# A change to a kernel

A Trainium2 kernel in Tile. Each change is traced through the code before it is run; then its result is given, and at the end why.

## The inputs

From the reference program:

~~~python
kernel_name = 'mk_recurrent_d1_jaxref_r8_f6554f'
_drawn_inputs = setup_inputs
def setup_inputs(seed: int=0):
    np.random.seed(seed)
    _w = jnp.asarray
    def _L0_attn_setup():
        import jax, jax.numpy as jnp
        import numpy as np
        B, L, D = (2, 256, 256)
        H, G, E = (16, 4, 128)
        KV = H // G
        OUT = D
        key = jax.random.key(seed)
        ks = jax.random.split(key, 12)
        s_in = 1.0 / np.sqrt(D)
        s_o = 1.0 / np.sqrt(H * E)
        return {'x': jax.random.normal(ks[0], (B, L, D), jnp.float32), 'Wq': jax.random.normal(ks[1], (D, H * E), jnp.float32) * s_in, 'bq': jnp.zeros((H * E,), jnp.float32), 'Wk': jax.random.normal(ks[2], (D, KV * E), jnp.float32) * s_in, 'bk': jnp.zeros((KV * E,), jnp.float32), 'Wv': jax.random.normal(ks[3], (D, KV * E), jnp.float32) * s_in, 'bv': jnp.zeros((KV * E,), jnp.float32), 'Wo': jax.random.normal(ks[4], (H * E, OUT), jnp.float32) * s_o, 'bo': jnp.zeros((OUT,), jnp.float32), 'gamma': jnp.ones((OUT,), jnp.float32), 'beta': jnp.zeros((OUT,), jnp.float32)}
    _L0_attn_in = _L0_attn_setup()
    def _L0_ffn_setup():
        import jax, jax.numpy as jnp
        import numpy as np
        HIDDEN = 256
        INTER = 1024
        BATCH, LOCAL_SEQ = (2, 512)
        key = jax.random.key(seed)
        k1, k2, k3 = jax.random.split(key, 3)
        h_shard = jax.random.normal(k1, (BATCH, LOCAL_SEQ, HIDDEN), dtype=jnp.float32)
        w_gate_up = jax.random.normal(k2, (2 * INTER, HIDDEN), dtype=jnp.float32) * 0.02
        w_down = jax.random.normal(k3, (HIDDEN, INTER), dtype=jnp.float32) * 0.02
        return {'h_shard': h_shard, 'w_gate_up': w_gate_up, 'w_down': w_down}
    _L0_ffn_in = _L0_ffn_setup()
    _d = {'L0_attn_x': _L0_attn_in['x'], 'L0_attn_Wq': _L0_attn_in['Wq'], 'L0_attn_bq': _L0_attn_in['bq'], 'L0_attn_Wk': _L0_attn_in['Wk'], 'L0_attn_bk': _L0_attn_in['bk'], 'L0_attn_Wv': _L0_attn_in['Wv'], 'L0_attn_bv': _L0_attn_in['bv'], 'L0_attn_Wo': _L0_attn_in['Wo'], 'L0_attn_bo': _L0_attn_in['bo'], 'L0_attn_gamma': _L0_attn_in['gamma'], 'L0_attn_beta': _L0_attn_in['beta'], 'L0_ffn_w_gate_up': _L0_ffn_in['w_gate_up'], 'L0_ffn_w_down': _L0_ffn_in['w_down']}
    _x0 = _d['L0_attn_x']
    _d['L0_attn_x'] = jax.random.normal(jax.random.fold_in(jax.random.key(seed), 1), (4, 512, 256), dtype=_x0.dtype)
    del _x0
    return _d
def setup_inputs(seed=0):
    import zlib
    import numpy as np
    out = dict(_drawn_inputs(seed))
    spreads = {'L0_attn_bq': (0.0, 0.8),
     'L0_attn_bk': (0.0, 0.8),
     'L0_attn_bv': (0.0, 0.8),
     'L0_attn_bo': (0.0, 0.8),
     'L0_attn_gamma': (1.0, 0.6),
     'L0_attn_beta': (0.0, 0.8)}
    factors = {'L0_attn_Wq': 8.0,
     'L0_attn_Wk': 8.0,
     'L0_attn_Wv': 8.0,
     'L0_attn_Wo': 8.0,
     'L0_ffn_w_gate_up': 2.798}
    for name, (base, spread) in spreads.items():
        noise = np.random.default_rng([zlib.crc32(name.encode()), seed]).standard_normal(out[name].shape)
        drawn = base * np.exp(spread * noise) if base else spread * noise
        out[name] = jnp.asarray(drawn.astype(out[name].dtype))
    for name, factor in factors.items():
        out[name] = (out[name] * factor).astype(out[name].dtype)
    return out
~~~

## The kernel

This version passes the check below.

~~~python
import math
from contextlib import ExitStack, contextmanager, nullcontext
import concourse.bass as bass
import concourse.tile as tile
from concourse import mybir
from concourse.bass import ds, ts
from concourse.masks import make_identity
from concourse._compat import with_exitstack
F32 = mybir.dt.float32
F32R = mybir.dt.float32r
AF = mybir.ActivationFunctionType
ALU = mybir.AluOpType
PSUM = bass.MemoryType.PSUM
DRAM = bass.MemoryType.DRAM
P = 128
EPS = 1e-5
S = 32
MASK = -1e9
HIGHEST = 3.4028235e38
TUNE = {'a0': 0.119, 'a1': 0.3, 's0': 0.673, 's1': 0.335, 't0': 0.293, 't1': 0.231, 'w0': 0.519, 'w1': 0.5, 'o0': -0.076, 'o1': 0.537, 'gelu_at': (0, 1), 'gelu_pos': 0.0, 'fin_g': 1, 'fin_pos': 0.616, 'gelu_behind': 'ctx', 'qd': (1, 2, 1, 0), 'l0': 0.295, 'l1': 0.095, 'l2': 0.234, 'end': {'tab': -1.229, 'T1': 0.136, 'W1': 0.362, 'T0': 0.1, 'W0': 1.019, 'Ob': 0.072, 'Obs': 0.05, 'O1': 0.6, 'O1s': 0, 'O0': 1.0199999999999998, 'key': 'ctx', 'keyb': 'pT', 'G3': 0.1, 'F3': 0.101, 'Gb': 0.5, 'Fb': 0.65, 'vec': True}}
@with_exitstack
def kernel_body(
    ctx: ExitStack,
    tc: tile.TileContext,
    x: bass.AP,
    wq: bass.AP,
    bqT: bass.AP,
    wk: bass.AP,
    bkT: bass.AP,
    wv: bass.AP,
    bvT: bass.AP,
    wo: bass.AP,
    bo: bass.AP,
    gamma: bass.AP,
    beta: bass.AP,
    wguT: bass.AP,
    wdT: bass.AP,
    out: bass.AP,
):
    nc = tc.nc
    B, L, D = x.shape
    E = bqT.shape[0]
    H = bqT.shape[1]
    KV = bkT.shape[1]
    G = H // KV
    INTER = wdT.shape[0]
    NT = L // P
    ND = D // P
    NI = INTER // P
    assert E == P and L == 512 and KV * E == 512 and G == 4 and ND == 2
    SCALE = 1.0 / math.sqrt(E)
    const = ctx.enter_context(tc.tile_pool(name="const", bufs=1))
    work = ctx.enter_context(tc.tile_pool(name="work", bufs=2))
    psum = ctx.enter_context(tc.tile_pool(name="psum", bufs=2, space=PSUM))
    dram = ctx.enter_context(tc.tile_pool(name="dram", bufs=1, space=DRAM))
    latest = {}
    @contextmanager
    def behind(*keys):
        with ExitStack() as stack:
            for k in keys:
                for ins in latest[k]:
                    stack.enter_context(tc.issue_after(ins.ins))
            yield
    def pair(tag, bufs, name, n=512):
        return work.tile([P, 2, n], F32R, tag=tag, bufs=bufs, name=name)
    def split_psum(dst, src, bias=None):
        hi, lo = dst[:, 0], dst[:, 1]
        if bias is None:
            first = nc.scalar.copy(hi, src)
            second = nc.vector.tensor_tensor(lo, src, hi.bitcast(F32), ALU.subtract)
        else:
            first = nc.scalar.activation(hi, src, AF.Identity, bias=bias)
            second = nc.vector.scalar_tensor_tensor(lo, src, bias, hi.bitcast(F32), ALU.add, ALU.subtract)
        return first, second
    def product(out_ap, lhs, rhs, first, last, **kw):
        nc.tensor.matmul(out_ap, lhs[0], rhs[0], start=first, stop=False, **kw)
        nc.tensor.matmul(out_ap, lhs[0], rhs[1], start=False, stop=False, **kw)
        nc.tensor.matmul(out_ap, lhs[1], rhs[0], start=False, stop=last, **kw)
    mhalf = const.tile([P, NT], F32, name="mhalf")
    nc.gpsimd.memset(mhalf, -0.5)
    warm = const.tile([P, 1], F32, name="warm")
    nc.scalar.activation(warm, mhalf[:, 0:1], AF.Silu)
    def split_sbuf(dst, src, hi_on, lo_on):
        if hi_on is nc.scalar:
            nc.scalar.copy(dst[0], src)
        else:
            hi_on.tensor_scalar(dst[0], src, 1.0, 1.0, ALU.mult, ALU.mult)
        lo_on.tensor_tensor(dst[1], src, dst[0].bitcast(F32), ALU.subtract)
    def load_w(name, views, hi_on=None, lo_on=None):
        st = work.tile([P, 1024], F32, tag="stage", bufs=2, name=f"st_{name}")
        at = 0
        for v in views:
            n = math.prod(v.shape[1:])
            dst = st[:, ds(at, n)]
            if len(v.shape) == 3:
                dst = dst.rearrange("p (a n) -> p a n", a=v.shape[1])
            nc.sync.dma_start(dst, v)
            at += n
        w = work.tile([P, 2, 1024], F32R, tag="w", bufs=10, name=f"w_{name}")
        n = 512
        for k in range(1024 // n):
            split_sbuf(
                (w[:, 0, ts(k, n)], w[:, 1, ts(k, n)]), st[:, ts(k, n)], hi_on or nc.gpsimd, lo_on or nc.gpsimd
            )
        return w
    p_tiles = [const.tile([P, NT, L], F32, name=f"p{k}") for k in range(2)]
    def clear(p, n):
        for t in range(NT - 1):
            nc.gpsimd.memset(p[:, t, ds(n - P + (t + 1) * S, P - (t + 1) * S)], 0.0)
    def load_x(b):
        if b < 2:
            t = work.tile([P, NT, D], F32, tag="xT", bufs=2, name=f"x_{b}")
        else:
            t = p_tiles[0][:, ts(b - 2, 2)].rearrange("p a n -> p (a n)").rearrange("p (t d) -> p t d", d=D)
        if b > 0:
            nc.sync.dma_start(t, x[b].rearrange("(t p) d -> p t d", p=P))
        return t
    gu_v = wguT.rearrange("(c p) (u f) -> c p u f", p=P, u=2)
    wd_v = wdT.rearrange("(f p) n -> p f n", p=P)
    wq_v = wq.rearrange("(c p) (r g e) -> c g p r e", p=P, r=G, g=KV)
    wo_v = wo.rearrange("(r g e) n -> g e r n", r=G, g=KV)
    xs = {0: load_x(0)}
    st_first = work.tile([P, ND, 2, 2, P], F32, tag="stage", bufs=2, name="st_gu0")
    def load_first(f):
        for c in range(ND):
            nc.sync.dma_start(st_first[:, c, :, f], gu_v[c][:, :, ts(f, P)])
    for t in range(0, NT, 2):
        for k in range(2):
            nc.sync.dma_start(xs[0][:, t + k], x[0, ts(t + k, P)])
        load_first(t // 2)
    w_first = work.tile([P, 2, 1024], F32R, tag="w", bufs=10, name="w_gu0")
    def split_first(f, lo_on=None):
        v = w_first.rearrange("p s (c u f n) -> p s c u f n", c=ND, u=2, f=2)
        for c in range(ND):
            split_sbuf((v[:, 0, c, :, f], v[:, 1, c, :, f]), st_first[:, c, :, f], nc.scalar, lo_on or nc.gpsimd)
    ident = const.tile([P, P], F32, name="ident")
    make_identity(nc, ident)
    warm_up = psum.tile([P, P], F32, tag="y0", bufs=1, name="warm_up")
    for _ in range(16):
        nc.tensor.transpose(warm_up, ident, ident)
    mv = const.tile([P, B, NT, 2], F32, name="mv")
    rstd = const.tile([P, B, NT], F32, name="rstd")
    def moments(dst, src, name):
        st = work.tile([P, nc.vector.BN_STATS_DIM], F32, tag="st", bufs=4, name=name)
        nc.vector.bn_stats(st, src)
        nc.vector.bn_aggr(dst, st)
    def inverse_root(dst, var):
        nc.vector.tensor_scalar(dst, var, EPS, 1.0, ALU.add, ALU.mult)
        nc.gpsimd.tensor_tensor(dst, dst, mhalf[:, : dst.shape[1]], ALU.pow)
    def stats(b, t0, t1):
        for t in range(t0, t1):
            moments(mv[:, b, t], xs[b][:, t], f"st_{b}_{t}")
        inverse_root(rstd[:, b, t0:t1], mv[:, b, t0:t1, 1])
    xT_dram = [dram.tile([P, ND, 2, L], F32, tag=f"xT{b}", name=f"xT_dram_{b}") for b in range(B)]
    fin_dram = [dram.tile([P, NT, 3, D], F32, tag=f"fin{b}", name=f"fin_dram_{b}") for b in range(B)]
    def normed(b, t):
        xn = work.tile([P, D], F32, tag="xn", bufs=2, name=f"xn_{b}_{t}")
        nc.vector.tensor_scalar(
            xn, xs[b][:, t], mv[:, b, t, 0:1], rstd[:, b, t : t + 1], ALU.subtract, ALU.mult
        )
        nc.sync.dma_start(fin_dram[b][:, t, 0], xn)
        return xn
    xT = {}
    def transposed(b, t):
        if t == 0:
            xT[b] = [pair("pt", 4, f"xT_{b}_{c}") for c in range(ND)]
        xn = [normed(b, t), normed(b, t + 1)]
        pt = psum.tile([P, ND, 2, P], F32, tag="t", bufs=2, name=f"pxt_{b}_{t}")
        for c in range(ND):
            for k in range(2):
                nc.tensor.transpose(pt[:, c, k], xn[k][:, ts(c, P)], ident)
        for c in range(ND):
            dst = xT[b][c][:, :, ds(t * P, 2 * P)]
            latest["xT"] = split_psum(dst, pt[:, c].rearrange("p k q -> p (k q)"))
        if t + 2 == NT:
            for c in range(ND):
                nc.sync.dma_start(xT_dram[b][:, c], xT[b][c].bitcast(F32))
    def reload(b):
        xT[b] = [pair("xT", 2, f"xT_{b}_{c}_again") for c in range(ND)]
        for c in range(ND):
            nc.sync.dma_start(xT[b][c].bitcast(F32), xT_dram[b][:, c])
    def x_pair(b, c):
        return xT[b][c][:, 0], xT[b][c][:, 1]
    stats(0, 0, 1)
    stats(0, 1, 2)
    stats(0, 2, 3)
    stats(0, 3, 4)
    transposed(0, 0)
    split_first(0)
    transposed(0, 2)
    split_first(1)
    wgu = [w_first]
    mask = const.tile([P, L], F32, name="mask")
    nc.gpsimd.memset(mask, 0.0)
    for r in range(G):
        nc.gpsimd.affine_select(
            out=mask[ts(r, S), ds(L - S, S)],
            in_=mask[ts(r, S), ds(L - S, S)],
            compare_op=ALU.is_ge,
            fill=MASK / SCALE,
            base=0,
            pattern=[[-1, S]],
            channel_multiplier=1,
        )
    for s in range(1, 4):
        with behind("xT"):
            wgu.append(
                load_w(
                    f"gu{s}",
                    [gu_v[c][:, :, ts(s, 256)] for c in range(ND)],
                    nc.scalar,
                    nc.gpsimd if s == 2 else nc.vector,
                )
            )
    for b in range(1, B):
        xs[b] = load_x(b)
    wd = [load_w(f"d{s}", [wd_v[:, ts(s, 4)]]) for s in range(2)]
    bq_sb = const.tile([P, H], F32, name="bq_sb")
    bk_sb = const.tile([P, KV], F32, name="bk_sb")
    bv_sb = const.tile([P, KV], F32, name="bv_sb")
    bo_sb = const.tile([P, D], F32, name="bo_sb")
    gb_sb = work.tile([P, 2, D], F32, tag="q0", bufs=2, name="gb_sb")
    gamma_sb, beta_sb = gb_sb[:, 0], gb_sb[:, 1]
    nc.sync.dma_start(gamma_sb, gamma.partition_broadcast(P))
    nc.sync.dma_start(beta_sb, beta.partition_broadcast(P))
    nc.sync.dma_start(bk_sb, bkT)
    nc.sync.dma_start(bq_sb, bqT)
    nc.sync.dma_start(bv_sb, bvT)
    nc.sync.dma_start(bo_sb, bo.partition_broadcast(P))
    ff_tags = [("s", 2), ("s", 2), ("t", 2), ("t", 2), ("mm", 1), ("c", 1)]
    def h_tiles(b):
        if b % 2 == 0 or b + 1 == B:
            for k in range(2 if b % 2 == 0 else 1):
                t = work.tile([P, G, 2, L], F32R, tag="q", bufs=2, name=f"hq_{b}_{k}")
                yield from (t[:, r] for r in range(G))
        else:
            yield from (pair("k", 4, f"hk_{b}_{k}") for k in range(4))
        if b % 2:
            yield from (pair("v", 5, f"hv_{b}_{k}") for k in range(4))
    n_ff = 0
    places = None
    inner = {}
    def gate_up(b, f):
        nonlocal n_ff, places
        ps = []
        w = wgu[f // 2]
        for u in range(2):
            tags = ff_tags if b + 1 < B else ff_tags[:4]
            tag, bufs = tags[n_ff % len(tags)]
            n_ff += 1
            ps.append(psum.tile([P, L], F32, tag=tag, bufs=bufs, name=f"pg_{b}_{f}_{u}"))
        parts = 2 if (b, f) == (0, 0) else 1
        n = L // parts
        for m in range(parts):
            for u in range(2):
                for c in range(ND):
                    at = c * 512 + u * 256 + (f % 2) * P
                    hi, lo = x_pair(b, c)
                    product(
                        ps[u][:, ts(m, n)],
                        (w[:, 0, ds(at, P)], w[:, 1, ds(at, P)]),
                        (hi[:, ts(m, n)], lo[:, ts(m, n)]),
                        m == 0 and c == 0,
                        c == ND - 1,
                        skip_group_check=parts > 1,
                    )
        h = work.tile([P, L], F32, tag="ctx", bufs=2, name=f"h_{b}_{f}")
        nc.scalar.activation(h, ps[0], AF.Silu)
        nc.vector.tensor_tensor(h, h, ps[1], ALU.mult)
        if f == 0:
            places = h_tiles(b)
        hT = next(places)
        nc.scalar.copy(hT[:, 0], h)
        nc.vector.tensor_tensor(hT[:, 1], h, hT[:, 0].bitcast(F32), ALU.subtract)
        inner[b, f] = hT
    def down(b, t):
        pd = psum.tile([P, D], F32, tag=f"y{t % 2}", bufs=1, name=f"pd_{b}_{t}")
        for f in range(NI):
            hT = inner[b, f][:, :, ts(t, P)]
            w = wd[f // 4][:, :, ts(f % 4, D)]
            product(pd, (hT[:, 0], hT[:, 1]), (w[:, 0], w[:, 1]), f == 0, f == NI - 1)
        g = work.tile([P, 3, D], F32, tag="gate", bufs=2, name=f"gate_{b}_{t}")
        latest.setdefault("gate", []).append(nc.scalar.activation(g[:, 0], pd, AF.Silu))
        eng = nc.gpsimd if b + 1 < B else nc.vector
        eng.tensor_tensor(g[:, 1], g[:, 0], gamma_sb, ALU.mult)
        eng.tensor_tensor(g[:, 2], g[:, 0], beta_sb, ALU.mult)
        eng.tensor_tensor(g[:, 2], g[:, 2], xs[b][:, t], ALU.add)
        nc.sync.dma_start(fin_dram[b][:, t, 1:], g[:, 1:])
    kT, vv, qT, probs, pT, ctxT = {}, {}, {}, {}, {}, {}
    wqs, wos = {}, {}
    q0, k0 = {}, {}
    banks = ["mm", "c"]
    def free_bank():
        banks.append(banks.pop(0))
        return banks[-1]
    def whole(dst, t):
        nc.gpsimd.tensor_tensor(dst, t[:, 0].bitcast(F32), t[:, 1].bitcast(F32), ALU.add)
    def keys(b, g):
        pk = psum.tile([P, L], F32, tag=free_bank(), bufs=1, name=f"pk_{b}_{g}")
        for c in range(ND):
            at = c * 512 + g * E
            product(pk, (wk_sb[:, 0, ds(at, E)], wk_sb[:, 1, ds(at, E)]), x_pair(b, c), c == 0, c == ND - 1)
        k = pair("k", 4, f"kT_{b}_{g}")
        split_psum(k, pk, bk_sb[:, g : g + 1])
        kT[b, g] = k
        k0[b, g] = work.tile([P, P], F32, tag="k0", bufs=2, name=f"k0_{b}_{g}")
        whole(k0[b, g], k[:, :, :P])
    def values(b, t):
        pv = psum.tile([P, KV * E], F32, tag=free_bank(), bufs=1, name=f"pv_{b}_{t}")
        for c in range(ND):
            xp = x_pair(b, c)
            product(
                pv,
                (xp[0][:, ts(t, P)], xp[1][:, ts(t, P)]),
                (wv_sb[:, 0, ts(c, 512)], wv_sb[:, 1, ts(c, 512)]),
                c == 0,
                c == ND - 1,
            )
        v = pair("v", 5, f"v_{b}_{t}")
        split_psum(v, pv)
        vv[b, t] = v
    def queries(b, g, r):
        h = r * KV + g
        pq = psum.tile([P, L], F32, tag=free_bank(), bufs=1, name=f"pq_{b}_{h}")
        w = wqs[g]
        for c in range(ND):
            at = c * 512 + r * E
            product(pq, (w[:, 0, ds(at, E)], w[:, 1, ds(at, E)]), x_pair(b, c), c == 0, c == ND - 1)
        if r == 0:
            qT[b, g] = work.tile([P, 2, L // S, G, S], F32R, tag="q", bufs=2, name=f"qT_{b}_{g}")
            q0[b, g] = work.tile([P, NT, G, S], F32, tag="q0", bufs=2, name=f"q0_{b}_{g}")
        q = qT[b, g][:, :, :, r]
        split_psum(q, pq.rearrange("p (t n) -> p t n", n=S), bq_sb[:, h : h + 1])
        whole(q0[b, g][:, :, r], q[:, :, :NT])
    def scores(b, g, i, t):
        n = (i + 1) * P
        seen = i * P + (t + 1) * S
        k = kT[b, g]
        if t == 0:
            if (b, g, i) in steps[-3:]:
                p = work.tile([P, NT, n], F32, tag="w", bufs=10, name=f"p_{b}_{g}_{i}")
                clear(p, n)
            else:
                p = p_tiles[steps.index((b, g, i)) % 2][:, :, L - n :]
            least = work.tile([P, NT], F32, tag="least", bufs=3, name=f"least_{b}_{g}_{i}")
            total = work.tile([P, NT], F32, tag="total", bufs=3, name=f"total_{b}_{g}_{i}")
            probs[b, g, i] = p, least, total
        p, least, total = probs[b, g, i]
        r = t
        ps = psum.tile([P, L], F32, tag="s", bufs=2, name=f"ps_{b}_{g}_{i}_{t}")
        if i == 0:
            q = q0[b, g][:, t].rearrange("p r n -> p (r n)")
            nc.tensor.matmul(ps[:, :seen], q, k0[b, g][:, :seen], start=True, stop=True)
        else:
            q = qT[b, g][:, :, i * NT + t].rearrange("p s r n -> p s (r n)")
            product(
                ps[:, :seen],
                (q[:, 0], q[:, 1]),
                (k[:, 0, :seen], k[:, 1, :seen]),
                True,
                True,
            )
        pr = p[:, t, :seen]
        nc.vector.tensor_tensor_reduce(
            pr,
            ps[:, :seen],
            mask[:, L - seen :],
            scale=-SCALE,
            scalar=HIGHEST,
            op0=ALU.add,
            op1=ALU.min,
            accum_out=least[:, r : r + 1],
        )
        with behind("gate") if (b, g, i) == (0, 0, 0) else nullcontext():
            exp = nc.scalar.activation(
                pr,
                pr,
                AF.Exp,
                bias=least[:, r : r + 1],
                scale=-1.0,
                accum_out=total[:, r : r + 1],
            )
        if r == 0:
            latest["exp"] = []
        latest["exp"].append(exp)
        if (b, g) == (B - 1, KV - 1):
            latest[f"exp{i}"] = latest["exp"]
        latest["dve"] = [nc.vector.reciprocal(total[:, r : r + 1], total[:, r : r + 1])]
        latest["pool"] = [nc.gpsimd.tensor_scalar(pr, pr, total[:, r : r + 1], 1.0, ALU.mult, ALU.mult)]
    def transposed_probs(b, g, i, j):
        p = probs[b, g, i][0]
        pt = psum.tile([P, G, NT, S], F32, tag="t", bufs=2, name=f"pt_{b}_{g}_{i}_{j}")
        for t in range(NT):
            nc.tensor.transpose(pt[:, :, t], p[:, t, ts(j, P)], ident)
        t = pair("pt", 4, f"pT_{b}_{g}_{i}_{j}")
        latest["pT"] = split_psum(t, pt.rearrange("p r t n -> p (r t n)"))[:1]
        pT[b, g, i, j] = t
    def weighted(b, g, i, j):
        if j == 0:
            tag = "mm" if (b, g, i) == steps[-1] else "c"
            ctxT[b, g, i] = psum.tile([P, G * P], F32, tag=tag, bufs=1, name=f"pc_{b}_{g}_{i}")
        pc = ctxT[b, g, i]
        t = pT.pop((b, g, i, j))
        v = vv[b, j][:, :, ts(g, E)]
        product(pc, (v[:, 0], v[:, 1]), (t[:, 0], t[:, 1]), j == 0, j == i)
        if j == i:
            c = pair("stage" if (b, g, i) == steps[-1] else "ctx", 2, f"ctxT_{b}_{g}_{i}")
            latest["ctx"] = split_psum(c, pc, bv_sb[:, g : g + 1])[:1]
            ctxT[b, g, i] = c
    acc, ys = {}, {}
    mv2 = const.tile([P, B, NT, 2], F32, name="mv2")
    def projected(b, g, i, r):
        first = g == 0 and r == 0 and i < 2
        if first:
            acc[b, i] = psum.tile([P, 2, D], F32, tag=f"y{i}", bufs=1, name=f"py_{b}_{i}")
        py = acc[b, i % 2][:, i // 2]
        c = ctxT[b, g, i]
        product(
            py,
            (c[:, 0, ts(r, P)], c[:, 1, ts(r, P)]),
            (wos[g][:, 0, ts(r, D)], wos[g][:, 1, ts(r, D)]),
            first,
            g == KV - 1 and r == G - 1,
            skip_group_check=True,
        )
        if g == KV - 1 and r == G - 1:
            if b not in ys:
                ys[b] = work.tile([P, NT, D], F32, tag="stage", bufs=2, name=f"y_{b}")
            nc.vector.tensor_tensor(ys[b][:, i], py, bo_sb, ALU.add)
    def activated(b, tiles):
        t0, t1 = min(tiles), max(tiles) + 1
        nc.scalar.activation(ys[b][:, t0:t1], ys[b][:, t0:t1], AF.Gelu)
    fin = {}
    def load_fin(b, t, tag="gate"):
        fin[b, t] = work.tile([P, 3, D], F32, tag=tag, bufs=2, name=f"fin_{b}_{t}")
        nc.sync.dma_start(fin[b, t], fin_dram[b][:, t])
    def finished(b, t, last):
        y = ys[b][:, t]
        f = fin.pop((b, t))
        (nc.vector if last else nc.gpsimd).tensor_tensor(y, y, f[:, 0], ALU.add)
        moments(mv2[:, b, t], y, f"st2_{b}_{t}")
        rs = work.tile([P, 1], F32, tag="rs2", name=f"rs2_{b}_{t}")
        inverse_root(rs, mv2[:, b, t, 1:2])
        nc.vector.scalar_tensor_tensor(y, y, mv2[:, b, t, 0:1], f[:, 1], ALU.subtract, ALU.mult)
        nc.vector.scalar_tensor_tensor(y, y, rs, f[:, 2], ALU.mult, ALU.add)
        nc.sync.dma_start(out[b].rearrange("(t p) d -> t p d", p=P)[t], y)
    for b in range(1, B):
        with behind("xT"):
            stats(b, 0, NT)
    wk_sb = load_w("k", [wk.rearrange("(c p) n -> p c n", p=P)])
    wv_sb = load_w("v", [wv.rearrange("(c p) n -> p c n", p=P)])
    def load_group(g, half=None):
        if half != 1:
            wqs[g] = load_w(f"q{g}", [wq_v[c, g] for c in range(ND)])
        if half != 0:
            wos[g] = load_w(f"o{g}", [wo_v[g]])
    load_group(0)
    steps = []
    for b in range(B):
        for g in range(KV):
            order = range(NT)
            if (b, g) == (B - 1, KV - 1):
                order = reversed(order)
            steps += [(b, g, i) for i in order]
    for b in range(B):
        for f in range(NI):
            gate_up(b, f)
            if b > 0 and f < NT:
                down(b - 1, f)
            if b + 1 < B:
                if f in (3, 5):
                    transposed(b + 1, f - 3)
                if b + 2 == B and f == NI - 1:
                    reload(0)
            elif f == 1:
                keys(0, 0)
            elif f < 2:
                pass
            elif f < 6:
                queries(0, 0, f - 2)
            elif f == 6:
                values(0, 0)
            else:
                keys(0, 1)
    for t in range(NT):
        down(B - 1, t)
    for p in p_tiles:
        clear(p, L)
    for r in range(G):
        scores(0, 0, 0, r)
        if r > 1:
            keys(0, r)
    values(0, 1)
    banks = ["mm"]
    load_group(1)
    def ahead(b, g, n):
        if g == 0 and n + 1 < NT and (b, n) != (0, 0):
            yield values, (b, n + 1)
        dist = TUNE.get("qd", (1, 1, 1, 1))
        mine = range(sum(dist[:n]), sum(dist[: n + 1]))
        if g + 1 < KV:
            for r in mine:
                yield queries, (b, g + 1, r)
        elif b + 1 < B:
            if n == 0:
                reload(b + 1)
            yield keys, (b + 1, n)
            for r in mine:
                yield queries, (b + 1, 0, r)
            if n == NT - 1:
                yield values, (b + 1, 0)
    def load_group_behind(g, half):
        with behind("pool"):
            load_group(g, half)
    def finished_behind(b, t):
        with behind("pool", "dve"):
            finished(b, t, False)
    def activated_behind(b, tiles):
        with behind(TUNE.get("gelu_behind", "ctx")):
            activated(b, tiles)
    for s, (b, g, i) in enumerate(steps[:-2]):
        n = s % NT
        chunks = []
        for m, (f, a) in enumerate(ahead(b, g, n)):
            pos = TUNE.get("a0", 0.01) + TUNE.get("a1", 0.3) * m
            chunks.append((min(pos, -1.0) if f is queries and n == NT - 1 else pos, f, a))
        for r in range(G):
            if s + 4 < len(steps):
                chunks.append((TUNE.get("s0", 0.05) + TUNE.get("s1", 0.17) * r, scores, steps[s + 1] + (r,)))
            elif s + 4 == len(steps):
                for m in range(1, 4):
                    chunks.append((TUNE.get("l0", 0.05) + TUNE.get("l1", 0.17) * r + TUNE.get("l2", 0.1) * m, scores, steps[s + m] + (r,)))
        for j in range(i + 1):
            chunks.append((TUNE.get("t0", 0.2) + TUNE.get("t1", 0.4) * j / (i + 1), transposed_probs, (b, g, i, j)))
            chunks.append((TUNE.get("w0", 0.45) + TUNE.get("w1", 0.5) * j / (i + 1), weighted, (b, g, i, j)))
        if s > 0:
            for r in range(G):
                chunks.append((TUNE.get("o0", 0.1) + TUNE.get("o1", 0.12) * r, projected, steps[s - 1] + (r,)))
        if b > 0:
            if (g, n) == TUNE.get("gelu_at", (0, NT - 1)):
                chunks.append((TUNE.get("gelu_pos", 0.0), activated_behind, (b - 1, range(NT))))
                chunks.append((0.2, load_fin, (b - 1, 0)))
            elif g == TUNE.get("fin_g", 1):
                if n + 1 < NT:
                    chunks.append((0.2, load_fin, (b - 1, n + 1)))
                chunks.append((TUNE.get("fin_pos", 0.7), finished_behind, (b - 1, n)))
        if b == 0 and g + 2 < KV and n in (1, 2):
            chunks.append((0.9, load_group_behind, (g + 2, n - 1)))
        for _, f, a in sorted(chunks, key=lambda c: c[0]):
            f(*a)
    third, before, s1, s0 = steps[-4:]
    for m, st in enumerate((third, before, s1, s0)):
        load_fin(B - 1, st[2], ("gate", "xT")[m // 2])
    def table():
        with behind(*(f"exp{i}" for i in range(NT))):
            nc.scalar.activation(warm, mhalf[:, 0:1], AF.Gelu)
    def activated_last(t, key):
        with behind(key):
            activated(B - 1, [t])
    E_ = TUNE.get("end", {})
    chunks = [(E_.get("tab", -1.0), table, ())]
    for j in range(s1[2] + 1):
        chunks.append((E_.get("T1", 0.0), transposed_probs, s1 + (j,)))
        chunks.append((E_.get("W1", 0.3), weighted, s1 + (j,)))
    for j in range(s0[2] + 1):
        chunks.append((E_.get("T0", 0.1), transposed_probs, s0 + (j,)))
        chunks.append((E_.get("W0", 0.4), weighted, s0 + (j,)))
    for r in range(G):
        chunks.append((E_.get("Ob", 0.2) + E_.get("Obs", 0.05) * r, projected, before + (r,)))
        chunks.append((E_.get("O1", 0.6) + E_.get("O1s", 0.0) * r, projected, s1 + (r,)))
        chunks.append((E_.get("O0", 0.7), projected, s0 + (r,)))
    key = E_.get("key", "exp0")
    chunks.append((E_.get("G3", 0.15), activated_last, (third[2], key)))
    chunks.append((E_.get("F3", 0.16), finished, (B - 1, third[2], False)))
    chunks.append((E_.get("Gb", 0.5), activated_last, (before[2], E_.get("keyb", "exp0"))))
    chunks.append((E_.get("Fb", 0.65), finished, (B - 1, before[2], False)))
    for _, f, a in sorted(chunks, key=lambda c: c[0]):
        f(*a)
    for _, _, t in (s1, s0):
        activated(B - 1, [t])
        finished(B - 1, t, E_.get("vec", True) or t == s0[2])
def kernel(
    L0_attn_x,
    L0_attn_Wq,
    L0_attn_bq,
    L0_attn_Wk,
    L0_attn_bk,
    L0_attn_Wv,
    L0_attn_bv,
    L0_attn_Wo,
    L0_attn_bo,
    L0_attn_gamma,
    L0_attn_beta,
    L0_ffn_w_gate_up,
    L0_ffn_w_down,
):
    import numpy as _np
    import concourse.bacc as _bacc
    from concourse.bass_utils import run_bass_kernel_spmd as _run
    given = {
        "x": L0_attn_x,
        "wq": L0_attn_Wq,
        "bqT": _np.asarray(L0_attn_bq).reshape(-1, P).T,
        "wk": L0_attn_Wk,
        "bkT": _np.asarray(L0_attn_bk).reshape(-1, P).T,
        "wv": L0_attn_Wv,
        "bvT": _np.asarray(L0_attn_bv).reshape(-1, P).T,
        "wo": L0_attn_Wo,
        "bo": L0_attn_bo,
        "gamma": L0_attn_gamma,
        "beta": L0_attn_beta,
        "wguT": _np.asarray(L0_ffn_w_gate_up).T,
        "wdT": _np.asarray(L0_ffn_w_down).T,
    }
    nc = _bacc.Bacc("TRN2", target_bir_lowering=False, num_devices=1, dynamic_dma_scratch_size=1024)
    arrays, args = {}, []
    for name, a in given.items():
        a = _np.ascontiguousarray(a)
        arrays[f"in_{name}_dram"] = a
        args.append(
            nc.dram_tensor(f"in_{name}_dram", a.shape, mybir.dt.from_np(a.dtype), kind="ExternalInput").ap()
        )
    shape = arrays["in_x_dram"].shape
    args.append(nc.dram_tensor("out_0_dram", shape, F32, kind="ExternalOutput").ap())
    with tile.TileContext(nc, schedule_with_timeline_sim=True) as tc:
        kernel_body(tc, *args)
    r = _run(nc, [arrays], core_ids=[0])
    return r.results[0]["out_0_dram"]
~~~

## The check

Each version is built for the chip and then run in the instruction-level simulator with its race detector on. The run must end, and the outputs must be finite and agree with the reference within bounds. A version can fail by a data race, a semaphore race, a deadlock, NaN or inf, wrong values, a read of memory that it has not written, or a refusal by the build. The simulator fills memory that was never written with NaN and refuses most reads of bytes that still belong to an earlier tile. Tile gives a tile its slot at its first write; tiles of one tag take their slots in the order in which the code first writes them, while other ready work may be reordered; a deadlock over slots is found when the kernel is built.

## Change 1, to the kernel above

~~~diff
--- before.py
+++ after.py
@@ -16,6 +16,7 @@
 EPS = 1e-5
 S = 32
 MASK = -1e9
+AHEAD = 3
 HIGHEST = 3.4028235e38
 TUNE = {'a0': 0.119, 'a1': 0.3, 's0': 0.673, 's1': 0.335, 't0': 0.293, 't1': 0.231, 'w0': 0.519, 'w1': 0.5, 'o0': -0.076, 'o1': 0.537, 'gelu_at': (0, 1), 'gelu_pos': 0.0, 'fin_g': 1, 'fin_pos': 0.616, 'gelu_behind': 'ctx', 'qd': (1, 2, 1, 0), 'l0': 0.295, 'l1': 0.095, 'l2': 0.234, 'end': {'tab': -1.229, 'T1': 0.136, 'W1': 0.362, 'T0': 0.1, 'W0': 1.019, 'Ob': 0.072, 'Obs': 0.05, 'O1': 0.6, 'O1s': 0, 'O0': 1.0199999999999998, 'key': 'ctx', 'keyb': 'pT', 'G3': 0.1, 'F3': 0.101, 'Gb': 0.5, 'Fb': 0.65, 'vec': True}}
 @with_exitstack
@@ -104,6 +105,7 @@
             )
         return w
     p_tiles = [const.tile([P, NT, L], F32, name=f"p{k}") for k in range(2)]
+    p_first = [const.tile([P, NT, P], F32, name=f"pf{k}") for k in range(2)]
     def clear(p, n):
         for t in range(NT - 1):
             nc.gpsimd.memset(p[:, t, ds(n - P + (t + 1) * S, P - (t + 1) * S)], 0.0)
@@ -153,6 +155,7 @@
         inverse_root(rstd[:, b, t0:t1], mv[:, b, t0:t1, 1])
     xT_dram = [dram.tile([P, ND, 2, L], F32, tag=f"xT{b}", name=f"xT_dram_{b}") for b in range(B)]
     fin_dram = [dram.tile([P, NT, 3, D], F32, tag=f"fin{b}", name=f"fin_dram_{b}") for b in range(B)]
+    w_dram = {(k, g): dram.tile([P, 2, 1024], F32, tag=f"w{k}{g}", name=f"w_dram_{k}{g}") for k in "qo" for g in range(KV)}
     def normed(b, t):
         xn = work.tile([P, D], F32, tag="xn", bufs=2, name=f"xn_{b}_{t}")
         nc.vector.tensor_scalar(
@@ -234,7 +237,7 @@
                 t = work.tile([P, G, 2, L], F32R, tag="q", bufs=2, name=f"hq_{b}_{k}")
                 yield from (t[:, r] for r in range(G))
         else:
-            yield from (pair("k", 4, f"hk_{b}_{k}") for k in range(4))
+            yield from (pair(("k","xT")[k%2], (3,2)[k%2], f"hk_{b}_{k}") for k in range(4))
         if b % 2:
             yield from (pair("v", 5, f"hv_{b}_{k}") for k in range(4))
     n_ff = 0
@@ -300,7 +303,7 @@
         for c in range(ND):
             at = c * 512 + g * E
             product(pk, (wk_sb[:, 0, ds(at, E)], wk_sb[:, 1, ds(at, E)]), x_pair(b, c), c == 0, c == ND - 1)
-        k = pair("k", 4, f"kT_{b}_{g}")
+        k = pair("k", 3, f"kT_{b}_{g}")
         split_psum(k, pk, bk_sb[:, g : g + 1])
         kT[b, g] = k
         k0[b, g] = work.tile([P, P], F32, tag="k0", bufs=2, name=f"k0_{b}_{g}")
@@ -322,7 +325,7 @@
     def queries(b, g, r):
         h = r * KV + g
         pq = psum.tile([P, L], F32, tag=free_bank(), bufs=1, name=f"pq_{b}_{h}")
-        w = wqs[g]
+        w = wqs[b * KV + g]
         for c in range(ND):
             at = c * 512 + r * E
             product(pq, (w[:, 0, ds(at, E)], w[:, 1, ds(at, E)]), x_pair(b, c), c == 0, c == ND - 1)
@@ -340,6 +343,8 @@
             if (b, g, i) in steps[-3:]:
                 p = work.tile([P, NT, n], F32, tag="w", bufs=10, name=f"p_{b}_{g}_{i}")
                 clear(p, n)
+            elif i == 0:
+                p = p_first[(b * KV + g) % 2]
             else:
                 p = p_tiles[steps.index((b, g, i)) % 2][:, :, L - n :]
             least = work.tile([P, NT], F32, tag="least", bufs=3, name=f"least_{b}_{g}_{i}")
@@ -385,9 +390,39 @@
         latest["exp"].append(exp)
         if (b, g) == (B - 1, KV - 1):
             latest[f"exp{i}"] = latest["exp"]
-        latest["dve"] = [nc.vector.reciprocal(total[:, r : r + 1], total[:, r : r + 1])]
-        latest["pool"] = [nc.gpsimd.tensor_scalar(pr, pr, total[:, r : r + 1], 1.0, ALU.mult, ALU.mult)]
+        if t == G - 1:
+            latest["dve"] = [nc.vector.reciprocal(total, total)]
+            for k in range(NT):
+                normalized(b, g, i, k)
+    def normalized(b, g, i, t):
+        p, _, total = probs[b, g, i]
+        pr = p[:, t, : i * P + (t + 1) * S]
+        latest["pool"] = [nc.gpsimd.tensor_scalar(pr, pr, total[:, t : t + 1], 1.0, ALU.mult, ALU.mult)]
+        if moved(b, g, i):
+            if t == 0:
+                turned[b, g, i] = work.tile([P, NT, i + 1, NT, S], F32, tag="w", bufs=10, name=f"pu_{b}_{g}_{i}")
+            u = turned[b, g, i]
+            nc.vector.transpose(u[:, :, :, t], p[:, t].rearrange("p (j c k) -> p c j k", c=NT, k=S))
+    def moved(b, g, i):
+        return i > 0 and (b, g, i) not in steps[-3:]
+    def exchanged(b, g, i):
+        u = turned.pop((b, g, i)).rearrange("p c j t n -> p (c j t n)")
+        n = (i + 1) * P
+        d = dram.tile([G, S, NT, n], F32, tag="pd", bufs=3, name=f"pd_{b}_{g}_{i}")
+        nc.sync.dma_start(d.rearrange("r k c n -> (r k) (c n)"), u)
+        w = work.tile([P, G, n], F32, tag="w", bufs=10, name=f"pw_{b}_{g}_{i}")
+        for c in range(NT):
+            nc.sync.dma_start(w[ts(c, S)], d[:, :, c].rearrange("r k n -> k r n"))
+        placed[b, g, i] = w
     def transposed_probs(b, g, i, j):
+        if moved(b, g, i):
+            src = placed[b, g, i][:, :, ts(j, P)]
+            t = pair("pt", 4, f"pT_{b}_{g}_{i}_{j}")
+            hi, lo = (t[:, k].rearrange("p (r n) -> p r n", r=G) for k in range(2))
+            nc.scalar.copy(hi, src)
+            (nc.gpsimd if j % 2 else nc.vector).tensor_tensor(lo, src, hi.bitcast(F32), ALU.subtract)
+            pT[b, g, i, j] = t
+            return
         p = probs[b, g, i][0]
         pt = psum.tile([P, G, NT, S], F32, tag="t", bufs=2, name=f"pt_{b}_{g}_{i}_{j}")
         for t in range(NT):
@@ -418,7 +453,7 @@
         product(
             py,
             (c[:, 0, ts(r, P)], c[:, 1, ts(r, P)]),
-            (wos[g][:, 0, ts(r, D)], wos[g][:, 1, ts(r, D)]),
+            (wos[b * KV + g][:, 0, ts(r, D)], wos[b * KV + g][:, 1, ts(r, D)]),
             first,
             g == KV - 1 and r == G - 1,
             skip_group_check=True,
@@ -449,12 +484,18 @@
             stats(b, 0, NT)
     wk_sb = load_w("k", [wk.rearrange("(c p) n -> p c n", p=P)])
     wv_sb = load_w("v", [wv.rearrange("(c p) n -> p c n", p=P)])
-    def load_group(g, half=None):
-        if half != 1:
-            wqs[g] = load_w(f"q{g}", [wq_v[c, g] for c in range(ND)])
-        if half != 0:
-            wos[g] = load_w(f"o{g}", [wo_v[g]])
-    load_group(0)
+    def load_group(kind, ph):
+        b, g = divmod(ph, KV)
+        to = wqs if kind == "q" else wos
+        if b == 0:
+            views = [wq_v[c, g] for c in range(ND)] if kind == "q" else [wo_v[g]]
+            to[ph] = load_w(f"{kind}{g}", views)
+            nc.sync.dma_start(w_dram[kind, g], to[ph].bitcast(F32))
+        else:
+            to[ph] = work.tile([P, 2, 1024], F32R, tag="w", bufs=10, name=f"w_{kind}_{b}_{g}")
+            nc.sync.dma_start(to[ph].bitcast(F32), w_dram[kind, g])
+    load_group("q", 0)
+    load_group("o", 0)
     steps = []
     for b in range(B):
         for g in range(KV):
@@ -482,36 +523,41 @@
                 values(0, 0)
             else:
                 keys(0, 1)
+    placed, turned = {}, {}
     for t in range(NT):
         down(B - 1, t)
     for p in p_tiles:
         clear(p, L)
+    for p in p_first:
+        clear(p, P)
+    load_group("q", 1)
     for r in range(G):
         scores(0, 0, 0, r)
-        if r > 1:
-            keys(0, r)
     values(0, 1)
     banks = ["mm"]
-    load_group(1)
+    for i in range(1, AHEAD):
+        for r in range(G):
+            scores(0, 0, i, r)
+            if i == AHEAD - 1 and r % 2:
+                queries(0, 1, r // 2)
+        exchanged(0, 0, i)
     def ahead(b, g, n):
         if g == 0 and n + 1 < NT and (b, n) != (0, 0):
             yield values, (b, n + 1)
-        dist = TUNE.get("qd", (1, 1, 1, 1))
-        mine = range(sum(dist[:n]), sum(dist[: n + 1]))
-        if g + 1 < KV:
-            for r in mine:
-                yield queries, (b, g + 1, r)
-        elif b + 1 < B:
-            if n == 0:
-                reload(b + 1)
-            yield keys, (b + 1, n)
-            for r in mine:
-                yield queries, (b + 1, 0, r)
-            if n == NT - 1:
-                yield values, (b + 1, 0)
-    def load_group_behind(g, half):
-        with behind("pool"):
-            load_group(g, half)
+        ph = b * KV + g
+        if n == NT - 1:
+            if ph + 2 < B * KV:
+                yield keys, divmod(ph + 2, KV)
+                for r in range(2):
+                    yield queries, (*divmod(ph + 2, KV), r)
+        if n == 0 and ph + 1 < B * KV:
+            for r in range(2, G):
+                yield queries, (*divmod(ph + 1, KV), r)
+        if g == KV - 1 and b + 1 < B and n == NT - 1:
+            yield values, (b + 1, 0)
+    def load_group_behind(kind, ph):
+        with behind("pool") if ph < KV else nullcontext():
+            load_group(kind, ph)
     def finished_behind(b, t):
         with behind("pool", "dve"):
             finished(b, t, False)
@@ -523,13 +569,13 @@
         chunks = []
         for m, (f, a) in enumerate(ahead(b, g, n)):
             pos = TUNE.get("a0", 0.01) + TUNE.get("a1", 0.3) * m
-            chunks.append((min(pos, -1.0) if f is queries and n == NT - 1 else pos, f, a))
-        for r in range(G):
-            if s + 4 < len(steps):
-                chunks.append((TUNE.get("s0", 0.05) + TUNE.get("s1", 0.17) * r, scores, steps[s + 1] + (r,)))
-            elif s + 4 == len(steps):
-                for m in range(1, 4):
-                    chunks.append((TUNE.get("l0", 0.05) + TUNE.get("l1", 0.17) * r + TUNE.get("l2", 0.1) * m, scores, steps[s + m] + (r,)))
+            chunks.append((pos, f, a))
+        if s + AHEAD < len(steps):
+            step = steps[s + AHEAD]
+            for r in range(G):
+                chunks.append((TUNE["s0"] + TUNE["s1"] * r, scores, step + (r,)))
+            if moved(*step):
+                chunks.append((1.9, exchanged, step))
         for j in range(i + 1):
             chunks.append((TUNE.get("t0", 0.2) + TUNE.get("t1", 0.4) * j / (i + 1), transposed_probs, (b, g, i, j)))
             chunks.append((TUNE.get("w0", 0.45) + TUNE.get("w1", 0.5) * j / (i + 1), weighted, (b, g, i, j)))
@@ -544,8 +590,13 @@
                 if n + 1 < NT:
                     chunks.append((0.2, load_fin, (b - 1, n + 1)))
                 chunks.append((TUNE.get("fin_pos", 0.7), finished_behind, (b - 1, n)))
-        if b == 0 and g + 2 < KV and n in (1, 2):
-            chunks.append((0.9, load_group_behind, (g + 2, n - 1)))
+        ph = b * KV + g
+        if n == 1 and ph + 1 < B * KV:
+            chunks.append((0.9, load_group_behind, ("o", ph + 1)))
+        if n == 0 and ph + 2 < B * KV:
+            chunks.append((0.9, load_group_behind, ("q", ph + 2)))
+        if n == 1 and g == KV - 2 and b + 1 < B:
+            chunks.append((0.9, reload, (b + 1,)))
         for _, f, a in sorted(chunks, key=lambda c: c[0]):
             f(*a)
     third, before, s1, s0 = steps[-4:]
~~~

### Trace

1. Hunks in diff order.
- `AHEAD = 3`: a constant.
- `p_first`: two const tiles `[P, NT, P]` F32.
- `w_dram`: eight DRAM tiles `[P, 2, 1024]`, tags `wq0`..`wo3`.
- `h_tiles`: the four tiles of the else branch go from tag `k` (4 bufs) to `k`, `xT`, `k`, `xT` with bufs 3 and 2.
- `keys`: tag `k` with 3 bufs.
- `queries` and `projected`: weights are indexed by `b * KV + g`.
- `scores`: `p_first` for i == 0; one reciprocal over `total`; `normalized` called four times.
- New `normalized`, `moved`, `exchanged`; `transposed_probs` reads `placed`. Tags touched: `w` (10), DRAM `pd` (3), `pt`.
- `load_group(kind, ph)` stores split weights to DRAM for b == 0 and reloads them later.
- Prologue: clears of `p_first`, `load_group("q", 1)`, scores of steps 1 and 2 in advance. `ahead` and the main chunk list are rescheduled.

2. Space. `p_first` adds 2 × 4 × 128 × 4 = 4096 bytes per partition. Tag `k` drops one slot of 2 × 512 × 4 = 4096 bytes. The `w` tag holds 8192-byte slots; `pu` at i = 3 is 4·4·4·32·4 = 8192 and `pw` is 4·512·4 = 8192, so the slot size stays. Tag `xT` has 4096-byte slots: x tiles are 4·256·4 = 4096 and a pair is 4096. The SBUF sum is unchanged.

3. The new operands. `nc.vector.transpose(u[:, :, :, t], ...)`: the input is `p[:, t]` viewed as [128, 4, i+1, 32], the output is `u[:, c, j, t, n]` at fixed t, also [128, 4, i+1, 32]. Both are in SBUF, in F32. The Trainium skill says the Vector transpose works in 32×32 blocks, which these are: four partition quadrants by 32-wide columns. After it, partition 32r+k holds, for each c and j, the query index n of block t for key 128j+32c+k. `exchanged` stores this as d[r, k, c, (j t n)] and loads partition 32c+k, head r, from d[r, k, c]. So `placed[:, r, ts(j, P)]` holds key 128j+32c+k on its partition and queries t·32+n in order. That is the layout that the old PE transposes gave `pT`, (r, t, n). The mapping closes.

4. Zero columns. `p_tiles[...][:, :, L - n:]` always ends at column L, and the never-written columns for row block t start at absolute column 512 − 128 + 32(t+1). `clear(p, L)` zeroes exactly those. `p_first` has n = 128 and `clear(p, P)` zeroes from 32(t+1). No unwritten read follows. `total` is complete before `reciprocal(total, total)`, because it is issued at t == 3 after all four exps.

5. Names. `turned` and `placed` are assigned before the first `scores`. `wqs[1]` is loaded before `queries(0, 1, ·)`; `wqs[ph + 2]` is loaded at (ph, n = 0) and first used at (ph, n = 3); `wos[ph + 1]` is loaded at (ph, 1) and first used one step into ph + 1. At n = 0, r = 2, 3 of ph + 1 complete the four heads. All are written first.

6. Slots of `w` in the main loop, before the `scores` of the last three steps: wk, wv, one or two q, two o, at most three `pw`, and one `pu`. With q(ph+1) done before position 0.9, the count at a `pw` allocation is 2 + 1 + 2 + 2 waiting + 1 `pu` + the new one = 9, within 10. Tag `k` with 3: `keys(ph + 2)` comes at (ph, 3), after the last `scores` of ph at (ph, 0), so in code order at most two are live. These close.

7. Tag `xT` in the FFN phase. Who holds its two slots? `load_x` takes `tag="xT", bufs=2` for b < 2, so x_0 and x_1 fill both. Their last readers are in `down`: `eng.tensor_tensor(g[:, 2], g[:, 2], xs[b][:, t], ALU.add)`, for b = 0 and b = 1. `down(b - 1, f)` is called in the loop of gate_up(b, ·), f = 0..3, so x_0 is last read by down(0, 3) during b = 1, and x_1 by down(1, 3) during b = 2.

8. The h tiles by b, with B = 4 from the `(4, 512, 256)` input. b = 0: `q` tiles, eight places. b = 1: `b % 2 == 0` is false and `b + 1 == B` is 2 == 4, false, so the else branch runs: hk_1_0 on `k`, hk_1_1 on `xT`, hk_1_2 on `k`, hk_1_3 on `xT`; then four `v`. b = 2: `q`. b = 3: one `q` tile, then `v`. So exactly b = 1 asks for two `xT` slots, at f = 1 and f = 3.

9. hk_1_1: does it get a slot? It is first written in gate_up(1, 1), while x_0 is still to be read by down(0, 1..3), later in the code. Those `down` calls need inner[0, ·], `wd`, tags `y0`/`y1` and `gate`, none of which depends on hk_1_1. The scheduler may run them while the write of hk_1_1 waits. After down(0, 3) reads `xs[0][:, 3]`, x_0's slot is free and hk_1_1 takes it. This alone can resolve.

10. hk_1_3: the next tile of the tag. The two slots are now hk_1_1 and x_1. Release of x_1 needs down(1, 0..3), because each adds `xs[1][:, t]` to `g[:, 2]`, and `g[:, 2]` comes from `g[:, 0]`, which is Silu of `pd`. `pd` sums `for f in range(NI): hT = inner[b, f][...]`, f = 3 included, so it reads hk_1_3. Release of hk_1_1 needs the same down(1, 0..3) matmuls, whose f = 3 products again read hk_1_3. Both holders wait on readers that wait for hk_1_3 to be written, and its write waits for a slot.

11. Can anything else break that? Reordering cannot: the chain slot → write of hk_1_3 → `pd_1_t` → add of `xs[1]` → release of x_1 is pure data dependence. A third buffer does not exist: the tag is given bufs 2 at every use (`load_x`, `h_tiles`, `reload`, and `load_fin` with `bufs=2`). The later xT tiles from `reload(0)` come at b = 2, f = 7, after the cycle. The former `k` tag had four free slots for these four tiles, and no x tile lived there.

12. Weighing. The transpose path, weight reload and cleared columns hold up. The cycle on tag `xT` between x_1, hk_1_1 and hk_1_3 is certain on every schedule and is a slot deadlock, found when the kernel is scheduled, before any simulated run. The forecast is a deadlock at the build, with hk_1_3 unable to get its slot.

Verdict before the run: it deadlocks (chance of passing: 4 in 100).

### Result

The version deadlocked.

~~~text
DeadlockException: Deadlock detected!
Tile hk_1_3_698 (needed by I-699, InstTensorCopy from kernel.py::276) is waiting for a slot of tag 'xT' of pool 'work' (bufs=2); all of that tag's slots are held by hk_1_1_596, x_1_225.
Tile pd_1_2_966 (needed by I-967, InstMatmult from kernel.py::77) is waiting for a slot of tag 'y0' of pool 'psum' (bufs=1); all of that tag's slots are held by pd_1_0_866.
Tile pd_1_3_1016 (needed by I-1017, InstMatmult from kernel.py::77) is waiting for a slot of tag 'y1' of pool 'psum' (bufs=1); all of that tag's slots are held by pd_1_1_916.
Tile pg_3_3_0_1337 (needed by I-1339, InstMatmult from kernel.py::77) is waiting for a slot of tag 't' of pool 'psum' (bufs=2); all of that tag's slots are held by pg_3_1_0_1213, pg_3_1_1_1214.
Tile h_3_1_1227 (needed by I-1228, InstActivation from kernel.py::271) is waiting for a slot of tag 'ctx' of pool 'work' (bufs=2); all of that tag's slots are held by h_1_3_695, h_3_0_1176.
Tile hq_3_0_1179 (needed by I-1180, InstTensorCopy from kernel.py::276) is waiting for a slot of tag 'q' of pool 'work' (bufs=2); all of that tag's slots are held by hq_2_0_863, hq_2_1_1081.
Tile pg_3_4_0_1397 (needed by I-1399, InstMatmult from kernel.py::77) is waiting for a slot of tag 's' of pool 'psum' (bufs=2); all of that tag's slots are held by pg_3_2_0_1275, pg_3_2_1_1276.
Tile st_q3_2216 (needed by I-2217, InstDMACopy from kernel.py::98) is waiting for a slot of tag 'stage' of pool 'work' (bufs=2); all of that tag's slots are held by st_o1_1931, st_q2_1848.
If the tiles on a line above must be live at the same time, raise bufs= for their tag or give some of them another tag.
  line 676, in kernel: with tile.TileContext(nc, schedule_with_timeline_sim=True) as tc:
~~~

## Trying a fix

Step 10 found this fault: the message's `hk_1_3` is its waiting tile, and `hk_1_1` and `x_1` hold both `xT` slots. Tag `k` has three slots, so only the fourth tile needs `xT`; `k%2` sends two there.

~~~diff
--- before.py
+++ after.py
@@ -238,5 +238,5 @@
                 yield from (t[:, r] for r in range(G))
         else:
-            yield from (pair(("k","xT")[k%2], (3,2)[k%2], f"hk_{b}_{k}") for k in range(4))
+            yield from (pair(("k", "xT")[k // 3], (3, 2)[k // 3], f"hk_{b}_{k}") for k in range(4))
         if b % 2:
             yield from (pair("v", 5, f"hv_{b}_{k}") for k in range(4))
~~~

`hk_1_0` to `hk_1_2` fill the three `k` slots. `hk_1_3` takes the slot of `x_0`, whose last reader, `down(0, 3)`, needs no b = 1 tile. `reload(0)` follows the last `down(1, t)`. No SBUF is added. In the main loop tag `w` recounts to nine of ten slots at most. The remaining risk is a fault that the deadlock hid, most likely in the blocked Vector transpose or the DRAM exchange, neither of which has run yet. Chance of passing: 81 in 100.

The patched version passed the check.

The patched version passed in the simulator, not run on a chip. The patch cures the slot deadlock and gives up only `hk_1_1` on `xT`; `hk_1_3` still waits for `x_0`. The cause's "only the fourth tile needs `xT`" is too strong: that tile needs a slot outside `k`, and `v` has five slots for four `hv` tiles, so by count one was free there. The forecast's feared second fault did not appear.

## Why change 1 failed

A tile's slot frees only after its last use, so a tile that waits for a slot needs at least one holder whose uses, reads and writes alike, do not depend on it. Here neither holder was one, as steps 7 to 11 show for `x_1`. For `hk_1_1` the link is different: its f = 1 products need not read `hk_1_3`, but later `down` calls need the single slots of `y0` and `y1`. Before the change, four `k` slots served the four tiles.

On a chip. The build stops while the instructions are being ordered, so no program exists and nothing reaches a chip.

The trace in hindsight. The trace's verdict is right, but step 10 gives a false reason for hk_1_1: its readers are the f = 1 products, which need not wait for the f = 3 products of the same sum. It stays held because `y0` and `y1` have one slot each, so down(1, 2) and down(1, 3) cannot start before pd_1_0 and pd_1_1 end; the trace did not count these slots. Steps 7 and 8 hold, and step 10 is right about `x_1`, but both holders had to be stuck. Step 9's expectation holds too: x_0's slot did pass on. Step 6's nine for `w` is one too many, on the safe side: at n = 0, where two `pw` tiles wait, the older `o` tile is last read before position 1.9, so in code order a `pw` allocation finds at most eight slots in use, its own included. The doubts closed in steps 3 to 6 (the F32 block transpose and its layout, the cleared columns, the slots of `w` and of `k` in the main loop) stand in lines that the patch leaves alone, and the patched version passed, which settles them for the check.

To carry over. When a change moves tiles onto a tag that already has holders, list each holder's reads and writes and ask whether any of them needs the very tile that is waiting for a slot, for example directly or through a slot of another tag; here a sum over all eight h tiles did for x_1, and the single slots of `y0` and `y1` did for hk_1_1. It is a deadlock only if every holder is stuck: in the patched version the last reader of x_1 still needs the waiting tile, but not that of x_0, whose slot hk_1_3 takes.
